# A change to a kernel

A Trainium2 kernel in raw Bass. Each change is traced through the code before it is run; then its result is given, and at the end why.

## The inputs

From the reference program:

~~~python
kernel_name = 'mk_cond_resid_d4_seqx_r8_958dd9'
~~~

The reference program's inputs, by name, type and shape:

~~~text
x: float32 [128, 32, 256]
itok_B_1_198: int32 [128]
itok_Bx257_0_4111: int32 [128, 257]
itok_B_37_3939: int32 [128]
itok_B_0_6: int32 [128]
itok_B_0_7: int32 [128]
fside_8xS_0: float32 [8, 32]
L0_cond_weights: float32 [200, 32, 32]
L1_cond_Wq: float32 [256, 256]
L1_cond_Wk: float32 [128, 256]
L1_cond_Wv: float32 [128, 256]
L1_cond_Wo: float32 [256, 256]
L1_cond_q_norm_scale: float32 [32]
L1_cond_k_norm_scale: float32 [32]
L1_cond_k_blocks: float32 [4112, 4, 16, 32]
L1_cond_v_blocks: float32 [4112, 4, 16, 32]
L2_cond_W: float32 [256, 256]
L2_cond_A: float32 [8, 16, 256]
L2_cond_Bm: float32 [8, 256, 16]
L2_cond_scalings: float32 [8]
L3_cond_weights: float32 [8, 32, 32]
~~~

## The kernel

This version passes the check below. Parts that the changes do not touch are left out, as marked.

~~~python
import numpy as np
import concourse.bass as bass
from concourse import mybir
from contextlib import ExitStack
F32 = mybir.dt.float32
I32 = mybir.dt.int32
ALU = mybir.AluOpType
ACT = mybir.ActivationFunctionType
AX = mybir.AxisListType
P = 128
B, T, D = 128, 32, 256
ROWS = B * T
BPT = P // T
TILES = ROWS // P
G, GSZ, HD = 4, 2, 32
H = G * GSZ
QK = (H + G) * HD
KV = G * HD
BLK = 16
NBLK = 257
CACHE = 4112
WINDOW = 128
SCALE = 256.0 ** -0.5
EPS = 1e-6
THETA = 10000.0
ROW_G = BLK * HD
ROW_B = G * ROW_G
WS = 3
NW = B * WS
RS = 11
RSP = 12
KEYS = RS * BLK
KC = KEYS // 2
PH = 4
PB = B // PH
PROWS = PB * T
UROWS = PROWS // 2
OFFS = WINDOW + BLK - 2
BIG = 1 << 20
NEG = -1.0e30
RANK = 16
NAD = P // RANK
TP = NBLK + 15
LAG = 3
STEPS = PB + LAG + 1
UNIT_AT = PB // 2 + LAG + 2
PIECES = {0: ("y", 0), 1: ("y", 1), 3: ("lo", 0)}
# ... lines 48 to 50 left out
TWO_PI_HI = 6.28125
TWO_PI_LO = float(2 * np.pi - 6.28125)
MAGIC = 12582912.0
PI = float(np.float32(3.1415925))
INV_FREQ = (np.float32(1.0) / np.float32(THETA) ** (np.arange(HD // 2, dtype=np.float32) / np.float32(HD // 2))).astype(np.float32)
def build(nc, a, dbg=None):
    ctx = ExitStack()
    with ctx:
        def sb(name, shape, dt=F32):
            return ctx.enter_context(nc.sbuf_tensor(name, shape, dt))
        def sem(name):
            return ctx.enter_context(nc.semaphore(name))
        def dram(name, shape, dt=F32):
            return nc.dram_tensor(name, shape, dt, kind="Internal").ap()
# ... lines 65 to 76 left out
        merged_k = dram("merged_k", [NW, ROW_B])
        merged_v = dram("merged_v", [NW, ROW_B])
        merged_v_by_head = merged_v.rearrange("n (g e) -> (n g) e", g=G)
        k_slots = dram("k_slots", [2, B * RSP], I32)
        v_slots = dram("v_slots", [2, B * G * RSP], I32)
# ... lines 82 to 97 left out
        gain = sb("gain", [P, H + G, HD])
        mask_wide = sb("mask_wide", [P, KEYS + OFFS])
        mask_at = sb("mask_at", [1, B], I32)
        eps_t = sb("eps_t", [P, 1])
        slot_idx = sb("slot_idx", [P, PH, 2 * 3 + 2 * RSP], I32)
# ... lines 103 to 106 left out
        own_any = sb("own_any", [P, WS * BLK], I32)
# ... lines 108 to 110 left out
        row_new = arena[:, 0:12288].rearrange("p (s e) -> p s e", s=WS * BLK)
        blk_k = arena[:, 12288:18432].rearrange("p (j e) -> p j e", j=WS)
        blk_v = arena[:, 18432:24576].rearrange("p (j e) -> p j e", j=WS)
# ... lines 114 to 156 left out
        r_int = sb("r_int", [P, 2 * RSP + 2 * G * RSP], I32)
        n_idx_bc = sb("n_idx_bc", [P, B], I32)
        ring = sb("ring", [P, 8032])
        def cut(at, n):
            return ring[:, at:at + n]
        PAIR = 2 * P
        xt = [cut(512 * s, 512).rearrange("p (i d) -> p i d", i=2) for s in range(2)]
        w0_bd = [cut(1024 + 256 * s, 256).rearrange("p (i n) -> p i n", i=2) for s in range(2)]
        x1t = [cut(1536 + 512 * s, 512).rearrange("p (c r) -> p c r", c=2) for s in range(2)]
        sq = [cut(2560 + 512 * s, 512) for s in range(2)]
        nrm, gained, rot_c, rot_s = (cut(3584 + 512 * n, 512) for n in range(4))
        kv_o = [cut(5632 + 512 * s, 512).rearrange("p (i n) -> p i n", i=2) for s in range(2)]
        q_o = kv_o
        qt = [cut(6656 + 512 * s, 512).rearrange("p (h r) -> p h r", h=GSZ) for s in range(2)]
        ssum = [cut(7680 + 16 * s, 16) for s in range(2)]
        rstd = [cut(7712 + 16 * s, 16) for s in range(2)]
        rtmp = [cut(7744 + 16 * s, 16) for s in range(2)]
# ... lines 174 to 181 left out
        SR, PR = 2, 4
# ... lines 183 to 198 left out
        bank = [ctx.enter_context(nc.psum_tensor(f"bank{i}", [P, 512], F32)) for i in range(8)]
# ... lines 200 to 207 left out
        S = {n: sem(n) for n in names}
        block = ctx.enter_context(nc.Block())
        PAIRS = TILES // 2
        def rounds(eng, do, last):
            def static(r):
                do(r, r % 2, lambda lo, hi=99: lo <= r < hi)
            for r in range(4):
                static(r)
            with eng.Fori(2, PAIRS // 2) as turn:
                for s in range(2):
                    do(2 * turn + s, s, lambda lo, hi=99: True)
            for r in range(PAIRS, last):
                static(r)
        def phases(eng, do):
            do(0, False, True)
            with eng.Fori(1, PH - 1) as ph:
                do(ph, True, True)
            do(PH - 1, True, False)
        def hold(eng):
            eng.sem_inc(S["held"], 1)
        @block.sync
        def _(sp):
# ... lines 230 to 258 left out
            sp.dma_start(b3_nat[:, :], b3_by_b.rearrange("(i j) d -> i (j d)", j=BPT)).then_inc(S["wgath_back"], 16)
            sp.wait_ge(S["dve_tab"], 1)
            sp.dma_start(writer_keys.rearrange("(b j) -> b j", j=WS), wkey).then_inc(S["keys_out"], 16)
            sp.wait_ge(S["keys_out"], 16)
            sp.dma_start(wkey_bc, writer_keys.rearrange("(o w) -> o w", o=1).broadcast_to([P, NW])).then_inc(S["keys_back"], 16)
            def pair_at(n):
                return bass.ds(n * PAIR if isinstance(n, int) else sp.snap(n * PAIR), PAIR)
            def a1(r, s, on):
                if on(0, PAIRS):
                    here = pair_at(r)
                    if on(2):
                        sp.wait_ge(S["l0_done"], r - 1)
                    hold(sp)
                    sp.dma_start(xt[s], x_rows[here, :].rearrange("(i p) d -> p i d", p=P)
                                 ).then_inc(S[f"xt_in{s}"], 16)
                if on(1, PAIRS + 1):
                    here = pair_at(r - 1)
                    sp.wait_ge(S["x1_ready"], r)
                    hold(sp)
                    sp.dma_start(x1_T.rearrange("c p r -> p c r")[:, :, here], x1t[1 - s]
                                 ).then_inc(S[f"x1_out{1 - s}"], 16)
                if on(3, PAIRS + 3):
                    here = pair_at(r - 3)
                    sp.wait_ge(S["rows_ready"], r - 2)
                    sp.wait_ge(S["v_copied"], r - 2)
                    hold(sp)
                    sp.dma_start(new_rows[here, :].rearrange("(i p) d -> p i d", p=P), kv_o[1 - s]
                                 ).then_inc(S[f"rows_out{1 - s}"], 16)
            rounds(sp, a1, PAIRS + 3)
            sp.wait_ge(S["dve_tab"], 2)
            for n in range(2):
                sp.dma_start(k_slots[n].rearrange("(b e) -> b e", e=RSP), r_int[:, RSP * n:RSP * n + RSP]).then_inc(S["slots_out"], 16)
                sp.dma_start(v_slots[n].rearrange("(b e) -> b e", e=G * RSP),
                             r_int[:, 24 + 48 * n:24 + 48 * n + 48]).then_inc(S["slots_out"], 16)
            sp.wait_ge(S["slots_out"], 64)
            for n in range(2):
                sp.dma_start(slot_idx[:, :, 3 * n:3 * n + 3],
                             k_slots[n].rearrange("(h p u) -> p h u", p=P, u=3)).then_inc(S["slots_back"], 16)
                sp.dma_start(slot_idx[:, :, 6 + RSP * n:6 + RSP * n + RSP],
                             v_slots[n].rearrange("(h p r) -> p h r", p=P, r=RSP)).then_inc(S["slots_back"], 16)
            for s in range(2):
                sp.wait_ge(S[f"x1_out{s}"], 16 * (PAIRS // 2))
            def a2(r, s, on):
                if on(0, PAIRS):
                    here = pair_at(r)
                    if on(2):
                        sp.wait_ge(S["q_done"], r - 1)
                    else:
                        sp.wait_ge(S["kv_done"], PAIRS)
                    hold(sp)
                    sp.dma_start(x1t[s], x1_T.rearrange("c p r -> p c r")[:, :, here]
                                 ).then_inc(S[f"x1_in{s}"], 16)
                if on(3, PAIRS + 3):
                    here = pair_at(r - 3)
                    sp.wait_ge(S["qt_ready"], r - 2)
                    hold(sp)
                    sp.dma_start(q_T.rearrange("h p r -> p h r")[:, :, here], qt[1 - s]
                                 ).then_inc(S[f"qt_out{1 - s}"], 16)
            rounds(sp, a2, PAIRS + 3)
            sp.wait_ge(S["merged_done"], 1)
            sp.dma_start(merged_k.rearrange("(b j) e -> b j e", j=WS), blk_k).then_inc(S["merged_out"], 16)
            sp.wait_ge(S["merged_done"], 2)
            sp.dma_start(merged_v.rearrange("(b j) e -> b j e", j=WS), blk_v).then_inc(S["merged_out"], 16)
            for s in range(2):
                sp.wait_ge(S[f"qt_out{s}"], 16 * (PAIRS // 2))
            def store(ph, i):
                sp.wait_ge(S["l3_moved"], 8 * ph + i + 1)
                sp.dma_start(out_rows[bass.ds(ph * PROWS + i * P, P), :], o_t[i % 2]).then_inc(S[f"out_done{i % 2}"], 16)
            def load_q(ph, half):
                sp.dma_start(qT_ph[:, :, half * UROWS:(half + 1) * UROWS],
                             q_T.rearrange("h p r -> p h r")[:, :, bass.ds(ph * PROWS + half * UROWS, UROWS)]).then_inc(S[f"q_in{half}"], 16)
            def load_x1(ph, half):
                sp.dma_start(xT_ph[:, :, half * UROWS:(half + 1) * UROWS],
                             x1_T.rearrange("c p r -> p c r")[:, :, bass.ds(ph * PROWS + half * UROWS, UROWS)]
                             ).then_inc(S[f"x1_unit{half}"], 16)
# ... lines 334 to 356 left out
        def _(pool):
            g = nc.gpsimd
            steps = [0]
            def link(ins):
                ins.then_inc(S["pool_step"], 1)
                steps[0] += 1
                pool.wait_ge(S["pool_step"], steps[0])
# ... lines 364 to 405 left out
            pool.wait_ge(S["pool_step"], steps[0])
            g.memset(cols[:, 15:16], 0.0).then_inc(S["pool_const"], 1)
            pool.wait_ge(S["wgath_back"], 16 * 9)
            def a1(r, s, on):
                if on(0, PAIRS):
                    if on(2):
                        pool.wait_ge(S["l0_done"], r - 1)
                    for i in range(2):
                        g.tensor_tensor(w0_bd[s][:, i, :].rearrange("p (j d) -> p j d", j=BPT),
                                        w0_all[:, bass.ds(r * 2 + i, 1), :].broadcast_to([P, BPT, T]),
                                        same_b[:, :, None].broadcast_to([P, BPT, T]), op=ALU.mult).then_inc(S["bd0_ready"], 1)
                    pool.wait_ge(S["bd0_ready"], 3 * r + 2)
                    g.tensor_tensor(w0_bd[s], w0_bd[s], ident[:, None, :].broadcast_to([P, 2, P]), op=ALU.add
                                    ).then_inc(S["bd0_ready"], 1)
            rounds(pool, a1, PAIRS)
            pool.wait_ge(S["own_known"], 1)
            for j in range(WS):
                for dst, src in ((blk_k, k_by_block), (blk_v, v_by_block)):
                    g.indirect_dma_start(dst[:, j, :], None, src, bass.IndirectOffsetOnAxis(ap=w_idx[:, j:j + 1], axis=0),
                                         bounds_check=CACHE - 1, oob_is_err=False).then_inc(S["blk_in"], 16)
            g.memset(arena[:, 0:12288], 0.0).then_inc(S["new_zero"], 1)
            pool.wait_ge(S["new_zero"], 1)
            for s in range(2):
                pool.wait_ge(S[f"rows_out{s}"], 16 * (PAIRS // 2))
            for n in range(WS * BLK):
                g.indirect_dma_start(row_new[:, n, :], None, new_rows, bass.IndirectOffsetOnAxis(ap=own_idx[:, n:n + 1], axis=0),
                                     bounds_check=ROWS - 1, oob_is_err=False).then_inc(S["rows_in"], 16)
            pool.wait_ge(S["slots_back"], 64)
            pool.wait_ge(S["merged_out"], 32)
            def gather(n, i):
                done = ("orig_in", "merged_in")[n]
                if i < 3:
                    g.indirect_dma_start(k_raw[:, i].rearrange("p g o d -> p (g o d)"), None, (k_by_block, merged_k)[n],
                                         bass.IndirectOffsetOnAxis(ap=slot_now[:, 3 * n + i:3 * n + i + 1], axis=0),
                                         bounds_check=(CACHE, NW)[n] - 1, oob_is_err=False).then_inc(S[done], 16)
                else:
                    r = i - 3
                    c = 6 + RSP * n + r
                    g.indirect_dma_start(v_raw[:, ROW_G * r:ROW_G * (r + 1)], None, (v_by_head, merged_v_by_head)[n],
                                         bass.IndirectOffsetOnAxis(ap=slot_now[:, c:c + 1], axis=0),
                                         bounds_check=(CACHE, NW)[n] * G - 1, oob_is_err=False).then_inc(S[done], 16)
            NG = 3 + RS
            g.tensor_copy(slot_now[:, :], slot_idx[:, 0, :]).then_inc(S["slots_now"], 1)
            pool.wait_ge(S["slots_now"], 1)
            for n in range(2):
                for i in range(NG):
                    gather(n, i)
                pool.wait_ge(S["orig_in"], 16 * NG)
            def spread_w3(ph, i):
                g.tensor_tensor(w3_bd[i % 4].rearrange("p (j d) -> p j d", j=BPT),
                                w3_all[:, bass.ds(ph * 8 + i, 1), :].broadcast_to([P, BPT, T]),
                                same_b[:, :, None].broadcast_to([P, BPT, T]), op=ALU.mult).then_inc(S["bd3_ready"], 1)
                pool.wait_ge(S["bd3_ready"], 16 * ph + 2 * i + 1)
                g.tensor_tensor(w3_bd[i % 4], w3_bd[i % 4], ident[:, :], op=ALU.add).then_inc(S["bd3_ready"], 1)
            def phase(ph, later, more):
                for b in range(PB + 1):
# ... lines 462 to 509 left out
        NWT = len(wtr)
        @block.tensor
        def _(pe):
# ... lines 513 to 520 left out
            pe.wait_ge(S["wgath_back"], 16 * 9)
            pe.wait_ge(S["wtr_moved"], NWT)
            nc.tensor.transpose(bank[6][:, 0:TILES], b3_nat[:, :], ident[0:TILES, 0:TILES]).then_inc(S["wtr_done"], 1)
            def a1(r, s, on):
                if on(0, PAIRS):
                    if on(2):
                        pe.wait_ge(S["x1_ready"], r - 1)
                    pe.wait_ge(S["bd0_ready"], 3 * r + 3)
                    pe.wait_ge(S[f"xt_in{s}"], 16 + 8 * (r - s))
                    for i in range(2):
                        for c in range(2):
                            last = mm(bank[s][:, c * PAIR + i * P:c * PAIR + i * P + P], xt[s][:, i, c * P:c * P + P],
                                      w0_bd[s][:, i, :], start=True, stop=True)
                    last.then_inc(S["l0_done"], 1)
                if on(1, PAIRS + 1):
                    pe.wait_ge(S["x1_ready"], r)
                    if on(3):
                        pe.wait_ge(S["dve_a"], 6 * (r - 2))
                        pe.wait_ge(S["v_copied"], r - 2)
                    for i in range(2):
                        for c in range(2):
                            last = mm(bank[3 - s][:, i * 256:i * 256 + 256], x1t[1 - s][:, c, i * P:i * P + P],
                                      wqkv[:, c, D:2 * D], start=c == 0, stop=c == 1)
                    last.then_inc(S["kv_done"], 1)
            rounds(pe, a1, PAIRS + 1)
            def a2(r, s, on):
                if on(0, PAIRS):
                    pe.wait_ge(S[f"x1_in{s}"], 16 + 8 * (r - s))
                    if on(2):
                        pe.wait_ge(S["dve_q"], 6 * (r - 1))
                    for i in range(2):
                        for c in range(2):
                            last = mm(bank[4 + s][:, i * 256:i * 256 + 256], x1t[s][:, c, i * P:i * P + P],
                                      wqkv[:, c, 0:D], start=c == 0, stop=c == 1)
                    last.then_inc(S["q_done"], 1)
                if on(2, PAIRS + 2):
                    pe.wait_ge(S["q_ready"], r - 1)
                    if on(4):
                        pe.wait_ge(S["qt_ready"], r - 3)
                    for h in range(GSZ):
                        for i in range(2):
                            last = nc.tensor.transpose(bank[6 + s][:, h * PAIR + i * P:h * PAIR + i * P + P],
                                                       q_o[s][:, i, h * P:h * P + P], ident[:, :])
                    last.then_inc(S["qtr_done"], 1)
            rounds(pe, a2, PAIRS + 2)
            def finish(w, piece, first):
                unit, half = w
                r0 = UROWS * half
                what, q = piece
                if what == "y":
                    if q == 0:
                        pe.wait_ge(S["o_moved"], 2 * unit + 2)
                        if not first:
                            pe.wait_ge(S["lo_moved"], unit)
                            pe.wait_ge(S["x3_moved"], 4 * unit)
                    for h in range(GSZ):
                        last = mm(bank[5 + q][:, :], woT[:, h, q * P:q * P + P], oT_ph[:, h, r0:r0 + UROWS],
                                  start=h == 0, stop=h == GSZ - 1)
                    last.then_inc(S["y_done"], 1)
                elif what == "lo":
                    pe.wait_ge(S["y_moved"], 2 * unit + 2)
                    for c in range(2):
                        last = mm(bank[5][:, :], aT[:, c, :], xT_ph[:, c, r0:r0 + UROWS], start=c == 0, stop=c == 1)
                    last.then_inc(S["lo_done"], 1)
                elif what == "x3":
                    pe.wait_ge(S["lo_moved"], unit + 1)
                    if q or not first:
                        pe.wait_ge(S["x3_moved"], 4 * unit + q)
                    rr = slice(r0 + q * P, r0 + q * P + P)
                    for c in range(2):
                        mm(bank[6][:, 0:D], xT_ph[:, c, rr], wT[:, c, :], start=c == 0, stop=False)
                    mm(bank[6][:, 0:D], low[:, q * P:q * P + P], bT[:, :], start=False, stop=True).then_inc(S["x3_done"], 1)
                else:
                    pe.wait_ge(S["x3_moved"], 4 * unit + q + 1)
                    pe.wait_ge(S["bd3_ready"], 8 * unit + 2 * q + 2)
                    if q or not first:
                        pe.wait_ge(S["l3_moved"], 4 * unit + q)
                    mm(bank[7][:, 0:D], w3_bd[q], x3[q % 2], start=True, stop=True).then_inc(S["l3_done"], 1)
# ... lines 599 to 601 left out
                def v_transposes(count):
                    for n in range(vt[0], vt[0] + count):
                        c, d4 = n // 8, n % 8
                        if n >= 2:
                            pe.wait_ge(S["vtr_moved"], 16 * ph + n - 1)
                        for d in range(4):
                            dd = 4 * d4 + d
                            last = nc.tensor.transpose(bank[2 + n % 2][0:KC, d * P:d * P + P],
                                                       v_raw[:, c * KC * HD + dd:(c + 1) * KC * HD:HD], ident[:, :])
                        last.then_inc(S["vtr_done"], 1)
                    vt[0] += count
# ... lines 613 to 671 left out
        def _(dve):
            v = nc.vector
            steps = [0]
            def link(ins):
                ins.then_inc(S["dve_pre"], 1)
                steps[0] += 1
                dve.wait_ge(S["dve_pre"], steps[0])
# ... lines 679 to 741 left out
            v.tensor_scalar(wkey[:, 2:3], wkey[:, 2:3], -1.0, None, ALU.add).then_inc(S["dve_tab"], 1)
# ... lines 743 to 768 left out
            def normed_heads(ps, heads, rs, gain_t, at, chain, base):
                n = 2 * heads * HD
                v4 = lambda t: t[:, 0:n].rearrange("p (i h d) -> p i h d", i=2, d=HD)
                v.tensor_tensor(v4(nrm), ps, rs.rearrange("p (i h) -> p i h", i=2)[:, :, :, None].broadcast_to([P, 2, heads, HD]),
                                op=ALU.mult).then_inc(S[chain], 1)
                dve.wait_ge(S[chain], base + 2)
                v.tensor_tensor(v4(gained), v4(nrm), gain_t[:, None].broadcast_to([P, 2, heads, HD]), op=ALU.mult
                                ).then_inc(S[chain], 1)
                dve.wait_ge(S[chain], base + 3)
                v.tensor_tensor(v4(rot_c), v4(gained), cos2[:, at, :][:, :, None, :].broadcast_to([P, 2, heads, HD]),
                                op=ALU.mult).then_inc(S[chain], 1)
                for half in range(2):
                    o, m = half * 16, 16 - half * 16
                    v.tensor_tensor(v4(rot_s)[:, :, :, o:o + 16], v4(gained)[:, :, :, m:m + 16],
                                    sin2[:, at, o:o + 16][:, :, None, :].broadcast_to([P, 2, heads, 16]), op=ALU.mult
                                    ).then_inc(S[chain], 1)
            dve.wait_ge(S["act_pre"], 4)
            def a1(r, s, on):
                if on(1, PAIRS + 1):
                    dve.wait_ge(S["sq_done"], r)
                    v.reduce_sum(ssum[1 - s][:, 0:2 * G], sq[1 - s][:, 0:2 * KV].rearrange("p (h d) -> p h d", d=HD), axis=AX.X
                                 ).then_inc(S["ms_done"], 1)
                if on(2, PAIRS + 2):
                    base = 6 * (r - 2)
                    dve.wait_ge(S["sqrt_done"], r - 1)
                    if on(3):
                        dve.wait_ge(S["rows_ready"], r - 2)
                    v.reciprocal(rstd[s][:, 0:2 * G], rtmp[s][:, 0:2 * G]).then_inc(S["dve_a"], 1)
                    dve.wait_ge(S["dve_a"], base + 1)
                    normed_heads(bank[2 + s][:, :].rearrange("p (i h d) -> p i h d", i=2, d=HD)[:, :, 0:G, :], G, rstd[s][:, 0:2 * G],
                                 gain[:, H:H + G, :], bass.ds((r - 2) * 2, 2), "dve_a", base)
                    dve.wait_ge(S["dve_a"], base + 6)
                    if on(4):
                        dve.wait_ge(S[f"rows_out{s}"], 8 * (r - 2 - s))
                    v.tensor_tensor(kv_o[s][:, :, 0:KV], rot_c[:, 0:2 * KV].rearrange("p (i n) -> p i n", i=2),
                                    rot_s[:, 0:2 * KV].rearrange("p (i n) -> p i n", i=2), op=ALU.add).then_inc(S["rows_ready"], 1)
            rounds(dve, a1, PAIRS + 2)
            for r in range(RSP):
# ... lines 807 to 812 left out
            for n, t in enumerate((r_a, r_b)):
                link(v.tensor_copy(r_int[:, RSP * n:RSP * n + RSP].rearrange("p (q u) -> p q u", u=3),
                                   t.rearrange("p (u q) -> p q u", u=3)))
                for g in range(G):
                    link(v.tensor_scalar(r_int[:, 24 + 48 * n + RSP * g:24 + 48 * n + RSP * g + RSP], t, float(G), float(g),
                                         ALU.mult, ALU.add))
            v.engine_nop().then_inc(S["dve_tab"], 1)
            def a2(r, s, on):
                if on(0, PAIRS):
                    dve.wait_ge(S["qsq_done"], r + 1)
                    v.reduce_sum(ssum[s][:, 0:2 * H], sq[s].rearrange("p (h d) -> p h d", d=HD), axis=AX.X
                                 ).then_inc(S["qms_done"], 1)
                if on(1, PAIRS + 1):
                    t, base = 1 - s, 6 * (r - 1)
                    dve.wait_ge(S["qsqrt_done"], r)
                    if on(2):
                        dve.wait_ge(S["q_ready"], r - 1)
                    else:
                        dve.wait_ge(S["rows_ready"], PAIRS)
                    v.reciprocal(rstd[t], rtmp[t]).then_inc(S["dve_q"], 1)
                    dve.wait_ge(S["dve_q"], base + 1)
                    normed_heads(bank[4 + t][:, :].rearrange("p (i h d) -> p i h d", i=2, d=HD), H, rstd[t],
                                 gain[:, 0:H, :], bass.ds((r - 1) * 2, 2), "dve_q", base)
                    dve.wait_ge(S["dve_q"], base + 6)
                    if on(3):
                        dve.wait_ge(S["qtr_done"], r - 2)
                    elif on(1, 2):
                        for n in range(2):
                            dve.wait_ge(S[f"rows_out{n}"], 16 * (PAIRS // 2))
                    v.tensor_tensor(q_o[t].rearrange("p i n -> p (i n)"), rot_c, rot_s, op=ALU.add).then_inc(S["q_ready"], 1)
            rounds(dve, a2, PAIRS + 1)
            dve.wait_ge(S["blk_in"], 16 * 6)
            dve.wait_ge(S["rows_in"], 16 * WS * BLK)
            for kv, blk in enumerate((blk_k, blk_v)):
                for j in range(WS):
                    out = blk[:, j, :].rearrange("p (g o d) -> p g o d", g=G, o=BLK)
                    data = row_new[:, j * BLK:(j + 1) * BLK, kv * KV:(kv + 1) * KV].rearrange("p o (g d) -> p g o d", g=G)
                    for g in range(G):
                        link(v.copy_predicated(out[:, g], own_any[:, j * BLK:(j + 1) * BLK, None].broadcast_to([P, BLK, HD]), data[:, g]))
                v.engine_nop().then_inc(S["merged_done"], 1)
            def finish(w, piece, first):
                unit, half, batch0, turn = w
                r0 = UROWS * half
                what, q = piece
                if what == "y":
                    dve.wait_ge(S[f"x1_unit{half}"], 16 * turn)
                    dve.wait_ge(S["y_done"], 2 * unit + q + 1)
                    v.tensor_tensor(xT_ph[:, q, r0:r0 + UROWS], bank[5 + q][:, :], xT_ph[:, q, r0:r0 + UROWS],
                                    op=ALU.add).then_inc(S["y_moved"], 1)
                elif what == "lo":
                    dve.wait_ge(S["lo_done"], unit + 1)
                    if not first:
                        dve.wait_ge(S["x3_done"], 4 * unit)
                    v.tensor_tensor(low[:, :].rearrange("p (b t) -> p b t", t=T),
                                    bank[5][:, :].rearrange("p (b t) -> p b t", t=T),
                                    adapt[:, bass.ds(batch0, 16)][:, :, None].broadcast_to([P, 16, T]),
                                    op=ALU.mult).then_inc(S["lo_moved"], 1)
            def phase(ph, later, more):
                def expand(q4):
                    if q4 % 4 == 0:
                        dve.wait_ge(S[f"q_in{q4 // 4}"], 16 * (ph + 1))
                    if q4 >= 2:
                        dve.wait_ge(S["s_done"], ph * PB + BPT * (q4 - 1))
                    for g in range(G):
                        last = v.tensor_scalar(
                            q_bd[q4 % 2][:, :, g, :].rearrange("p b (h t) -> p b h t", h=GSZ),
                            qT_ph[:, :, P * q4:P * q4 + P].rearrange("p h (b t) -> p b h t", b=BPT),
                            head_scale[:, g:g + 1], None, ALU.mult)
                    last.then_inc(S["qbd_ready"], 1)
# ... lines 882 to 952 left out
        def _(act):
            s_ = nc.scalar
            act.wait_ge(S["angles_ready"], 2)
            s_.activation(sin2[:, :, 0:16], turn_b, ACT.Sin, scale=-1.0).then_inc(S["act_pre"], 1)
            s_.activation(sin2[:, :, 16:32], turn_b, ACT.Sin).then_inc(S["act_pre"], 1)
            for half in range(2):
                s_.activation(cos2[:, :, 16 * half:16 * half + 16], turn_c, ACT.Sin).then_inc(S["act_pre"], 1)
            def a1(r, s, on):
                t = 1 - s
                if on(0, PAIRS):
                    act.wait_ge(S["l0_done"], r + 1)
                    if on(2):
                        act.wait_ge(S["kv_done"], r - 1)
                        act.wait_ge(S[f"x1_out{s}"], 8 * (r - s))
                    s_.activation(x1t[s].rearrange("p c r -> p (c r)"), bank[s][:, :], ACT.Copy).then_inc(S["x1_ready"], 1)
                if on(1, PAIRS + 1):
                    act.wait_ge(S["kv_done"], r)
                    if on(3):
                        act.wait_ge(S["ms_done"], r - 2)
                    ps = bank[2 + t][:, :].rearrange("p (i n) -> p i n", i=2)
                    s_.activation(sq[t][:, 0:2 * KV].rearrange("p (i n) -> p i n", i=2), ps[:, :, 0:KV], ACT.Square
                                  ).then_inc(S["sq_done"], 1)
                    if on(3):
                        act.wait_ge(S[f"rows_out{t}"], 8 * (r - 1 - t))
                    s_.activation(kv_o[t][:, :, KV:2 * KV], ps[:, :, KV:2 * KV], ACT.Copy).then_inc(S["v_copied"], 1)
                    act.wait_ge(S["ms_done"], r)
                    if on(3):
                        act.wait_ge(S["dve_a"], 6 * (r - 2))
                    s_.activation(rtmp[t][:, 0:2 * G], ssum[t][:, 0:2 * G], ACT.Sqrt, scale=1.0 / HD, bias=eps_t[:, 0:1]
                                  ).then_inc(S["sqrt_done"], 1)
            rounds(act, a1, PAIRS + 1)
            def a2(r, s, on):
                if on(0, PAIRS):
                    act.wait_ge(S["q_done"], r + 1)
                    if on(2):
                        act.wait_ge(S["qms_done"], r - 1)
                    else:
                        act.wait_ge(S["ms_done"], PAIRS)
                    s_.activation(sq[s], bank[4 + s][:, :], ACT.Square).then_inc(S["qsq_done"], 1)
                    act.wait_ge(S["qms_done"], r + 1)
                    if on(2):
                        act.wait_ge(S["dve_q"], 6 * (r - 1))
                    else:
                        act.wait_ge(S["dve_a"], 6 * PAIRS)
                    s_.activation(rtmp[s], ssum[s], ACT.Sqrt, scale=1.0 / HD, bias=eps_t[:, 0:1]).then_inc(S["qsqrt_done"], 1)
                if on(2, PAIRS + 2):
                    act.wait_ge(S["qtr_done"], r - 1)
                    if on(4):
                        act.wait_ge(S[f"qt_out{s}"], 8 * (r - 2 - s))
                    s_.activation(qt[s].rearrange("p h r -> p (h r)"), bank[6 + s][:, :], ACT.Copy).then_inc(S["qt_ready"], 1)
            rounds(act, a2, PAIRS + 2)
            def finish(w, piece, first):
                unit, q0 = w
                what, q = piece
                if what == "x3":
                    act.wait_ge(S["x3_done"], 4 * unit + q + 1)
                    if q > 1 or not first:
                        act.wait_ge(S["l3_done"], 4 * unit + q - 1)
                    s_.activation(x3[q % 2], bank[6][:, 0:D], ACT.Copy).then_inc(S["x3_moved"], 1)
                elif what == "l3":
                    act.wait_ge(S["l3_done"], 4 * unit + q + 1)
                    if q > 1 or not first:
                        act.wait_ge(S[f"out_done{q % 2}"], 32 * unit + 16 * (q // 2))
                    s_.activation(o_t[q % 2], bank[7][:, 0:D], ACT.Identity, bias=b3_all[:, bass.ds(q0 + q, 1)]
                                  ).then_inc(S["l3_moved"], 1)
# ... lines 1018 to 1051 left out
_INS = ["x", "itok_B_1_198", "itok_Bx257_0_4111", "itok_B_37_3939", "itok_B_0_6", "itok_B_0_7", "fside_8xS_0",
# ... lines 1053 to 1055 left out
def kernel(**inputs):
# ... lines 1057 to 1062 left out
    for name in _INS:
        arr = _np.ascontiguousarray(inputs[name])
        arrays[f"in_{name}"] = arr
        aps[name] = nc.dram_tensor(f"in_{name}", arr.shape, _mybir.dt.from_np(arr.dtype), kind="ExternalInput").ap()
    aps["out"] = nc.dram_tensor("out", (B, T, D), _mybir.dt.float32, kind="ExternalOutput").ap()
# ... lines 1068 to 1071 left out
~~~

## The check

Each version is built for the chip and then run in the instruction-level simulator with its race detector on. The run must end, and the outputs must be finite and agree with the reference within bounds. A version can fail by a data race, a semaphore race, a deadlock, NaN or inf, wrong values, a read of memory that it has not written, or a refusal by the build. The simulator fills memory that was never written with NaN and refuses most reads of bytes that still belong to an earlier tile.

## Change 1, to the kernel above

~~~diff
--- before.py
+++ after.py
@@ -208,15 +208,18 @@
         S = {n: sem(n) for n in names}
         block = ctx.enter_context(nc.Block())
         PAIRS = TILES // 2
-        def rounds(eng, do, last):
+        SPLIT = PAIRS - 4
+        def rounds(eng, do, last, between=None):
             def static(r):
-                do(r, r % 2, lambda lo, hi=99: lo <= r < hi)
+                do(r, r % 4, lambda lo, hi=99: lo <= r < hi)
             for r in range(4):
                 static(r)
-            with eng.Fori(2, PAIRS // 2) as turn:
-                for s in range(2):
-                    do(2 * turn + s, s, lambda lo, hi=99: True)
-            for r in range(PAIRS, last):
+            with eng.Fori(1, SPLIT // 4) as turn:
+                for s in range(4):
+                    do(4 * turn + s, s, lambda lo, hi=99: True)
+            if between:
+                between()
+            for r in range(SPLIT, last):
                 static(r)
         def phases(eng, do):
             do(0, False, True)
@@ -263,7 +266,8 @@
             sp.dma_start(wkey_bc, writer_keys.rearrange("(o w) -> o w", o=1).broadcast_to([P, NW])).then_inc(S["keys_back"], 16)
             def pair_at(n):
                 return bass.ds(n * PAIR if isinstance(n, int) else sp.snap(n * PAIR), PAIR)
-            def a1(r, s, on):
+            def a1(r, s4, on):
+                s = s4 % 2
                 if on(0, PAIRS):
                     here = pair_at(r)
                     if on(2):
@@ -285,20 +289,10 @@
                     sp.dma_start(new_rows[here, :].rearrange("(i p) d -> p i d", p=P), kv_o[1 - s]
                                  ).then_inc(S[f"rows_out{1 - s}"], 16)
             rounds(sp, a1, PAIRS + 3)
-            sp.wait_ge(S["dve_tab"], 2)
-            for n in range(2):
-                sp.dma_start(k_slots[n].rearrange("(b e) -> b e", e=RSP), r_int[:, RSP * n:RSP * n + RSP]).then_inc(S["slots_out"], 16)
-                sp.dma_start(v_slots[n].rearrange("(b e) -> b e", e=G * RSP),
-                             r_int[:, 24 + 48 * n:24 + 48 * n + 48]).then_inc(S["slots_out"], 16)
-            sp.wait_ge(S["slots_out"], 64)
-            for n in range(2):
-                sp.dma_start(slot_idx[:, :, 3 * n:3 * n + 3],
-                             k_slots[n].rearrange("(h p u) -> p h u", p=P, u=3)).then_inc(S["slots_back"], 16)
-                sp.dma_start(slot_idx[:, :, 6 + RSP * n:6 + RSP * n + RSP],
-                             v_slots[n].rearrange("(h p r) -> p h r", p=P, r=RSP)).then_inc(S["slots_back"], 16)
             for s in range(2):
                 sp.wait_ge(S[f"x1_out{s}"], 16 * (PAIRS // 2))
-            def a2(r, s, on):
+            def a2(r, s4, on):
+                s = s4 % 2
                 if on(0, PAIRS):
                     here = pair_at(r)
                     if on(2):
@@ -315,10 +309,6 @@
                     sp.dma_start(q_T.rearrange("h p r -> p h r")[:, :, here], qt[1 - s]
                                  ).then_inc(S[f"qt_out{1 - s}"], 16)
             rounds(sp, a2, PAIRS + 3)
-            sp.wait_ge(S["merged_done"], 1)
-            sp.dma_start(merged_k.rearrange("(b j) e -> b j e", j=WS), blk_k).then_inc(S["merged_out"], 16)
-            sp.wait_ge(S["merged_done"], 2)
-            sp.dma_start(merged_v.rearrange("(b j) e -> b j e", j=WS), blk_v).then_inc(S["merged_out"], 16)
             for s in range(2):
                 sp.wait_ge(S[f"qt_out{s}"], 16 * (PAIRS // 2))
             def store(ph, i):
@@ -406,7 +396,8 @@
             pool.wait_ge(S["pool_step"], steps[0])
             g.memset(cols[:, 15:16], 0.0).then_inc(S["pool_const"], 1)
             pool.wait_ge(S["wgath_back"], 16 * 9)
-            def a1(r, s, on):
+            def a1(r, s4, on):
+                s = s4 % 2
                 if on(0, PAIRS):
                     if on(2):
                         pool.wait_ge(S["l0_done"], r - 1)
@@ -430,8 +421,21 @@
             for n in range(WS * BLK):
                 g.indirect_dma_start(row_new[:, n, :], None, new_rows, bass.IndirectOffsetOnAxis(ap=own_idx[:, n:n + 1], axis=0),
                                      bounds_check=ROWS - 1, oob_is_err=False).then_inc(S["rows_in"], 16)
+            pool.wait_ge(S["dve_tab"], 2)
+            for n in range(2):
+                pool.dma_start(k_slots[n].rearrange("(b e) -> b e", e=RSP), r_int[:, RSP * n:RSP * n + RSP]).then_inc(S["slots_out"], 16)
+                pool.dma_start(v_slots[n].rearrange("(b e) -> b e", e=G * RSP),
+                             r_int[:, 24 + 48 * n:24 + 48 * n + 48]).then_inc(S["slots_out"], 16)
+            pool.wait_ge(S["slots_out"], 64)
+            for n in range(2):
+                pool.dma_start(slot_idx[:, :, 3 * n:3 * n + 3],
+                             k_slots[n].rearrange("(h p u) -> p h u", p=P, u=3)).then_inc(S["slots_back"], 16)
+                pool.dma_start(slot_idx[:, :, 6 + RSP * n:6 + RSP * n + RSP],
+                             v_slots[n].rearrange("(h p r) -> p h r", p=P, r=RSP)).then_inc(S["slots_back"], 16)
+            for n, (dst, blk) in enumerate(((merged_k, blk_k), (merged_v, blk_v))):
+                pool.wait_ge(S["merged_done"], n + 1)
+                pool.dma_start(dst.rearrange("(b j) e -> b j e", j=WS), blk).then_inc(S["merged_out"], 16)
             pool.wait_ge(S["slots_back"], 64)
-            pool.wait_ge(S["merged_out"], 32)
             def gather(n, i):
                 done = ("orig_in", "merged_in")[n]
                 if i < 3:
@@ -447,10 +451,13 @@
             NG = 3 + RS
             g.tensor_copy(slot_now[:, :], slot_idx[:, 0, :]).then_inc(S["slots_now"], 1)
             pool.wait_ge(S["slots_now"], 1)
-            for n in range(2):
-                for i in range(NG):
-                    gather(n, i)
-                pool.wait_ge(S["orig_in"], 16 * NG)
+            for i in range(NG):
+                gather(0, i)
+            pool.wait_ge(S["orig_in"], 16 * NG)
+            pool.wait_ge(S["merged_out"], 32)
+            for i in range(NG):
+                gather(1, i)
+            pool.wait_ge(S["qtr_done"], PAIRS)
             def spread_w3(ph, i):
                 g.tensor_tensor(w3_bd[i % 4].rearrange("p (j d) -> p j d", j=BPT),
                                 w3_all[:, bass.ds(ph * 8 + i, 1), :].broadcast_to([P, BPT, T]),
@@ -521,7 +528,8 @@
             pe.wait_ge(S["wgath_back"], 16 * 9)
             pe.wait_ge(S["wtr_moved"], NWT)
             nc.tensor.transpose(bank[6][:, 0:TILES], b3_nat[:, :], ident[0:TILES, 0:TILES]).then_inc(S["wtr_done"], 1)
-            def a1(r, s, on):
+            def a1(r, s4, on):
+                s = s4 % 2
                 if on(0, PAIRS):
                     if on(2):
                         pe.wait_ge(S["x1_ready"], r - 1)
@@ -534,23 +542,27 @@
                     last.then_inc(S["l0_done"], 1)
                 if on(1, PAIRS + 1):
                     pe.wait_ge(S["x1_ready"], r)
-                    if on(3):
-                        pe.wait_ge(S["dve_a"], 6 * (r - 2))
-                        pe.wait_ge(S["v_copied"], r - 2)
+                    if on(4):
+                        pe.wait_ge(S["dve_a"], 6 * (r - 4) + 1)
+                        pe.wait_ge(S["v_copied"], r - 3)
                     for i in range(2):
                         for c in range(2):
-                            last = mm(bank[3 - s][:, i * 256:i * 256 + 256], x1t[1 - s][:, c, i * P:i * P + P],
+                            last = mm(bank[2 + (s4 - 1) % 4][:, i * 256:i * 256 + 256], x1t[1 - s][:, c, i * P:i * P + P],
                                       wqkv[:, c, D:2 * D], start=c == 0, stop=c == 1)
                     last.then_inc(S["kv_done"], 1)
             rounds(pe, a1, PAIRS + 1)
-            def a2(r, s, on):
+            def a2(r, s4, on):
+                s = s4 % 2
                 if on(0, PAIRS):
                     pe.wait_ge(S[f"x1_in{s}"], 16 + 8 * (r - s))
-                    if on(2):
-                        pe.wait_ge(S["dve_q"], 6 * (r - 1))
+                    if on(4):
+                        pe.wait_ge(S["dve_q"], 6 * (r - 4) + 2)
+                    else:
+                        pe.wait_ge(S["dve_a"], 6 * (PAIRS - 4 + r) + 2)
+                        pe.wait_ge(S["v_copied"], PAIRS - 3 + r)
                     for i in range(2):
                         for c in range(2):
-                            last = mm(bank[4 + s][:, i * 256:i * 256 + 256], x1t[s][:, c, i * P:i * P + P],
+                            last = mm(bank[2 + s4][:, i * 256:i * 256 + 256], x1t[s][:, c, i * P:i * P + P],
                                       wqkv[:, c, 0:D], start=c == 0, stop=c == 1)
                     last.then_inc(S["q_done"], 1)
                 if on(2, PAIRS + 2):
@@ -783,7 +795,8 @@
                                     sin2[:, at, o:o + 16][:, :, None, :].broadcast_to([P, 2, heads, 16]), op=ALU.mult
                                     ).then_inc(S[chain], 1)
             dve.wait_ge(S["act_pre"], 4)
-            def a1(r, s, on):
+            def a1(r, s4, on):
+                s = s4 % 2
                 if on(1, PAIRS + 1):
                     dve.wait_ge(S["sq_done"], r)
                     v.reduce_sum(ssum[1 - s][:, 0:2 * G], sq[1 - s][:, 0:2 * KV].rearrange("p (h d) -> p h d", d=HD), axis=AX.X
@@ -795,7 +808,7 @@
                         dve.wait_ge(S["rows_ready"], r - 2)
                     v.reciprocal(rstd[s][:, 0:2 * G], rtmp[s][:, 0:2 * G]).then_inc(S["dve_a"], 1)
                     dve.wait_ge(S["dve_a"], base + 1)
-                    normed_heads(bank[2 + s][:, :].rearrange("p (i h d) -> p i h d", i=2, d=HD)[:, :, 0:G, :], G, rstd[s][:, 0:2 * G],
+                    normed_heads(bank[2 + (s4 - 2) % 4][:, :].rearrange("p (i h d) -> p i h d", i=2, d=HD)[:, :, 0:G, :], G, rstd[s][:, 0:2 * G],
                                  gain[:, H:H + G, :], bass.ds((r - 2) * 2, 2), "dve_a", base)
                     dve.wait_ge(S["dve_a"], base + 6)
                     if on(4):
@@ -817,39 +830,41 @@
                     link(v.tensor_scalar(r_int[:, 24 + 48 * n + RSP * g:24 + 48 * n + RSP * g + RSP], t, float(G), float(g),
                                          ALU.mult, ALU.add))
             v.engine_nop().then_inc(S["dve_tab"], 1)
-            def a2(r, s, on):
-                if on(0, PAIRS):
-                    dve.wait_ge(S["qsq_done"], r + 1)
-                    v.reduce_sum(ssum[s][:, 0:2 * H], sq[s].rearrange("p (h d) -> p h d", d=HD), axis=AX.X
+            def a2(r, s4, on):
+                s = s4 % 2
+                if on(1, PAIRS + 1):
+                    dve.wait_ge(S["qsq_done"], r)
+                    v.reduce_sum(ssum[1 - s][:, 0:2 * H], sq[1 - s].rearrange("p (h d) -> p h d", d=HD), axis=AX.X
                                  ).then_inc(S["qms_done"], 1)
-                if on(1, PAIRS + 1):
-                    t, base = 1 - s, 6 * (r - 1)
-                    dve.wait_ge(S["qsqrt_done"], r)
-                    if on(2):
-                        dve.wait_ge(S["q_ready"], r - 1)
+                if on(2, PAIRS + 2):
+                    base = 6 * (r - 2)
+                    dve.wait_ge(S["qsqrt_done"], r - 1)
+                    if on(3):
+                        dve.wait_ge(S["q_ready"], r - 2)
                     else:
                         dve.wait_ge(S["rows_ready"], PAIRS)
-                    v.reciprocal(rstd[t], rtmp[t]).then_inc(S["dve_q"], 1)
+                    v.reciprocal(rstd[s], rtmp[s]).then_inc(S["dve_q"], 1)
                     dve.wait_ge(S["dve_q"], base + 1)
-                    normed_heads(bank[4 + t][:, :].rearrange("p (i h d) -> p i h d", i=2, d=HD), H, rstd[t],
-                                 gain[:, 0:H, :], bass.ds((r - 1) * 2, 2), "dve_q", base)
+                    normed_heads(bank[2 + (s4 - 2) % 4][:, :].rearrange("p (i h d) -> p i h d", i=2, d=HD), H, rstd[s],
+                                 gain[:, 0:H, :], bass.ds((r - 2) * 2, 2), "dve_q", base)
                     dve.wait_ge(S["dve_q"], base + 6)
-                    if on(3):
-                        dve.wait_ge(S["qtr_done"], r - 2)
-                    elif on(1, 2):
+                    if on(4):
+                        dve.wait_ge(S["qtr_done"], r - 3)
+                    elif on(2, 3):
                         for n in range(2):
                             dve.wait_ge(S[f"rows_out{n}"], 16 * (PAIRS // 2))
-                    v.tensor_tensor(q_o[t].rearrange("p i n -> p (i n)"), rot_c, rot_s, op=ALU.add).then_inc(S["q_ready"], 1)
-            rounds(dve, a2, PAIRS + 1)
-            dve.wait_ge(S["blk_in"], 16 * 6)
-            dve.wait_ge(S["rows_in"], 16 * WS * BLK)
-            for kv, blk in enumerate((blk_k, blk_v)):
-                for j in range(WS):
-                    out = blk[:, j, :].rearrange("p (g o d) -> p g o d", g=G, o=BLK)
-                    data = row_new[:, j * BLK:(j + 1) * BLK, kv * KV:(kv + 1) * KV].rearrange("p o (g d) -> p g o d", g=G)
-                    for g in range(G):
-                        link(v.copy_predicated(out[:, g], own_any[:, j * BLK:(j + 1) * BLK, None].broadcast_to([P, BLK, HD]), data[:, g]))
-                v.engine_nop().then_inc(S["merged_done"], 1)
+                    v.tensor_tensor(q_o[s].rearrange("p i n -> p (i n)"), rot_c, rot_s, op=ALU.add).then_inc(S["q_ready"], 1)
+            def merge():
+                dve.wait_ge(S["blk_in"], 16 * 6)
+                dve.wait_ge(S["rows_in"], 16 * WS * BLK)
+                for kv, blk in enumerate((blk_k, blk_v)):
+                    for j in range(WS):
+                        out = blk[:, j, :].rearrange("p (g o d) -> p g o d", g=G, o=BLK)
+                        data = row_new[:, j * BLK:(j + 1) * BLK, kv * KV:(kv + 1) * KV].rearrange("p o (g d) -> p g o d", g=G)
+                        for g in range(G):
+                            link(v.copy_predicated(out[:, g], own_any[:, j * BLK:(j + 1) * BLK, None].broadcast_to([P, BLK, HD]), data[:, g]))
+                    v.engine_nop().then_inc(S["merged_done"], 1)
+            rounds(dve, a2, PAIRS + 2, merge)
             def finish(w, piece, first):
                 unit, half, batch0, turn = w
                 r0 = UROWS * half
@@ -957,8 +972,14 @@
             s_.activation(sin2[:, :, 16:32], turn_b, ACT.Sin).then_inc(S["act_pre"], 1)
             for half in range(2):
                 s_.activation(cos2[:, :, 16 * half:16 * half + 16], turn_c, ACT.Sin).then_inc(S["act_pre"], 1)
-            def a1(r, s, on):
-                t = 1 - s
+            def a1(r, s4, on):
+                s = s4 % 2
+                if on(2, PAIRS + 2):
+                    act.wait_ge(S["ms_done"], r - 1)
+                    if on(4):
+                        act.wait_ge(S["dve_a"], 6 * (r - 4) + 1)
+                    s_.activation(rtmp[s][:, 0:2 * G], ssum[s][:, 0:2 * G], ACT.Sqrt, scale=1.0 / HD, bias=eps_t[:, 0:1]
+                                  ).then_inc(S["sqrt_done"], 1)
                 if on(0, PAIRS):
                     act.wait_ge(S["l0_done"], r + 1)
                     if on(2):
@@ -969,32 +990,31 @@
                     act.wait_ge(S["kv_done"], r)
                     if on(3):
                         act.wait_ge(S["ms_done"], r - 2)
-                    ps = bank[2 + t][:, :].rearrange("p (i n) -> p i n", i=2)
-                    s_.activation(sq[t][:, 0:2 * KV].rearrange("p (i n) -> p i n", i=2), ps[:, :, 0:KV], ACT.Square
+                    ps = bank[2 + (s4 - 1) % 4][:, :].rearrange("p (i n) -> p i n", i=2)
+                    s_.activation(sq[1 - s][:, 0:2 * KV].rearrange("p (i n) -> p i n", i=2), ps[:, :, 0:KV], ACT.Square
                                   ).then_inc(S["sq_done"], 1)
-                    if on(3):
-                        act.wait_ge(S[f"rows_out{t}"], 8 * (r - 1 - t))
-                    s_.activation(kv_o[t][:, :, KV:2 * KV], ps[:, :, KV:2 * KV], ACT.Copy).then_inc(S["v_copied"], 1)
-                    act.wait_ge(S["ms_done"], r)
-                    if on(3):
-                        act.wait_ge(S["dve_a"], 6 * (r - 2))
-                    s_.activation(rtmp[t][:, 0:2 * G], ssum[t][:, 0:2 * G], ACT.Sqrt, scale=1.0 / HD, bias=eps_t[:, 0:1]
-                                  ).then_inc(S["sqrt_done"], 1)
-            rounds(act, a1, PAIRS + 1)
-            def a2(r, s, on):
+                if on(2, PAIRS + 2):
+                    ps = bank[2 + (s4 - 2) % 4][:, :].rearrange("p (i n) -> p i n", i=2)
+                    if on(4):
+                        act.wait_ge(S[f"rows_out{s}"], 8 * (r - 2 - s))
+                    s_.activation(kv_o[s][:, :, KV:2 * KV], ps[:, :, KV:2 * KV], ACT.Copy).then_inc(S["v_copied"], 1)
+            rounds(act, a1, PAIRS + 2)
+            def a2(r, s4, on):
+                s = s4 % 2
+                if on(2, PAIRS + 2):
+                    act.wait_ge(S["qms_done"], r - 1)
+                    if on(4):
+                        act.wait_ge(S["dve_q"], 6 * (r - 4) + 1)
+                    else:
+                        act.wait_ge(S["dve_a"], 6 * PAIRS)
+                    s_.activation(rtmp[s], ssum[s], ACT.Sqrt, scale=1.0 / HD, bias=eps_t[:, 0:1]).then_inc(S["qsqrt_done"], 1)
                 if on(0, PAIRS):
                     act.wait_ge(S["q_done"], r + 1)
                     if on(2):
                         act.wait_ge(S["qms_done"], r - 1)
                     else:
                         act.wait_ge(S["ms_done"], PAIRS)
-                    s_.activation(sq[s], bank[4 + s][:, :], ACT.Square).then_inc(S["qsq_done"], 1)
-                    act.wait_ge(S["qms_done"], r + 1)
-                    if on(2):
-                        act.wait_ge(S["dve_q"], 6 * (r - 1))
-                    else:
-                        act.wait_ge(S["dve_a"], 6 * PAIRS)
-                    s_.activation(rtmp[s], ssum[s], ACT.Sqrt, scale=1.0 / HD, bias=eps_t[:, 0:1]).then_inc(S["qsqrt_done"], 1)
+                    s_.activation(sq[s], bank[2 + s4][:, :], ACT.Square).then_inc(S["qsq_done"], 1)
                 if on(2, PAIRS + 2):
                     act.wait_ge(S["qtr_done"], r - 1)
                     if on(4):
~~~

### Trace

1. The hunks, in order (PAIRS = 32 // 2 = 16, SPLIT = 12).
- `rounds`: static rounds 0-3, `Fori(1, 3)` of four rounds (r = 4..11), `between()`, static 12..last; passes `s4 = r % 4`.
- SP: `s = s4 % 2`; slot DMAs (`slots_out`, `slots_back`) and `merged_k`/`merged_v` stores removed.
- Pool: takes those DMAs; the `merged_out` wait moves between `gather(0)` and `gather(1)`; new wait `qtr_done >= 16`.
- PE a1: KV output to `bank[2 + (s4 - 1) % 4]`; waits `dve_a >= 6*(r-4)+1`, `v_copied >= r-3` under `on(4)`.
- PE a2: Q output to `bank[2 + s4]`; new `dve_q`, `dve_a`, `v_copied` waits.
- DVE a1: reads `bank[2 + (s4 - 2) % 4]`.
- DVE a2: one round later; `merge` runs as `between`.
- ACT a1: Sqrt moves to the head of the round; the V copy moves to round pair + 2.
- ACT a2: Sqrt moves likewise; Square reads `bank[2 + s4]`.

2. The loop. Inside `Fori` every `on` is True, so r = 4..11 must satisfy every range. The highest lower bound is 4, the lowest upper bound 16. `elif on(2, 3)` is shadowed by `if on(4)`. Closed.

3. Bank indices. Pair p is written by PE a1 at r = p + 1 into `bank[2 + p % 4]`. ACT squares it at r = p + 1 with `(s4 - 1) % 4`. ACT copies V and DVE normalises at r = p + 2 with `(s4 - 2) % 4`. All name the same bank: pair 0 bank 2, pair 7 bank 5, pair 15 bank 5. In a2 PE writes pair r to `bank[2 + s4]` and DVE reads it at r + 2. Indices agree.

4. PE a1 overwriting a bank. At round r PE writes pair r-1 over pair r-5. DVE increments `dve_a` six times per pair: reciprocal (base+1), the `nrm` multiply that reads PSUM (base+2), then four more. Pair r-5 has base 6(r-5). The wait `6*(r-4)+1` is 6(r-5)+7, past all six. At r = 5: wait 7 against the 2 needed for pair 0. At r = 16: wait 73, pair 11's read is count 68. `v_copied >= r-3` covers pair r-4. The "+1" looks short but is a pair ahead of need. Can it be met? At r = 4, `dve_a >= 1` needs `sqrt_done >= 1`, from ACT round 2, which needs `ms_done >= 1`. None of this needs PE round 4. Closed.

5. PE a2. For r < 4 the previous user is KV pair 12 + r: `dve_a >= 6*(12+r)+2` is its PSUM read, `v_copied >= 13+r` its V copy, and the Square precedes both through `ms_done` and `sqrt_done`. At r = 3: 92 of 96 and 16 of 16. For r >= 4, `dve_q >= 6*(r-4)+2` is pair r-4's read. Exact.

6. `rtmp`, `ssum`, `sq`. ACT Sqrt at round r handles pair r-2 in slot s. It waits `ms_done >= r-1`, its reduce, and `dve_a >= 6*(r-4)+1`, the reciprocal of pair r-4 that read `rtmp[s]`. DVE's reduce at r writes `ssum[1-s]` for pair r-1; the Sqrt of pair r-3 read it. DVE round r-1 waited `sqrt_done >= r-2`, which is that Sqrt. `sq[1-s]` is guarded by `ms_done >= r-2`. In a2 the same holds with `qsqrt_done` and `qms_done`; the first a2 reduces follow DVE's a1 wait `sqrt_done >= 16`. Closed.

7. `kv_o`. The V copy of pair r-2 waits `rows_out{s} >= 8*(r-2-s)`: at r = 4, 16, the store of pair 0; at r = 17, 112, the store of pair 13. SP's store at round r waits `v_copied >= r-2`, pair r-3, as before. The first `q_o[0]` write at r = 2 waits for both `rows_out` at 128, which also covers `q_o[1]` at r = 3. Later writes wait `qtr_done >= r-3`, the transpose of pair r-4.

8. Two engines on one bank. In the old code ACT ran Square, V copy, then Sqrt for a pair, and DVE waited `sqrt_done` before `normed_heads`. The Sqrt's increment therefore came after both ACT reads of the bank. Is DVE's read still behind the V copy? New ACT round 2 issues:
- Sqrt of pair 0, `sqrt_done` = 1;
- after `l0_done >= 3`, `kv_done >= 1`, `x1_out0 >= 16`, the `x1t` copy;
- after `kv_done >= 2`, Square of pair 1 on bank 3;
- `s_.activation(kv_o[s][:, :, KV:2 * KV], ps[:, :, KV:2 * KV], ACT.Copy)` on bank 2.

DVE round 2 waits `sq_done >= 2` for its reduce, which is the Square just before that copy. It then waits `sqrt_done >= 1` (already met), runs the reciprocal, waits `dve_a >= 1`, and reads `bank[2]`, heads `0:G` of each half, columns 0:128 and 256:384. ACT reads columns 128:256 and 384:512 of bank 2, all 128 partitions.

DVE after ACT? DVE a1 never waits on `v_copied`; its waits are `sq_done`, `sqrt_done`, `rows_ready`, `dve_a`, `rows_out`. `rows_out{s} >= 8*(r-2-s)` stands after the PSUM read and names pair r-4. ACT after DVE? The copy at r = 2 has no wait; from r = 4 it waits only `rows_out{s}` for pair r-4. The `dve_a` wait at the head of ACT's round concerns pair r-4 too. Both reads are released by the same Square, so nothing orders them. The Trainium skill, "PSUM — Partial Sum Buffer", states that two engines on one bank and quadrant collide even read against read and at disjoint columns, with wrong data for readers. The pair recurs every round: r = 8 on bank 4, r = 17 on bank 5. This is an unordered PSUM bank conflict.

9. a2 for the same fault. ACT's only read of the Q bank is the Square; DVE's read of pair r-2 follows `qsqrt_done >= r-1`, which follows the reduce and so the Square. Meanwhile ACT squares pair r in another bank. Clean.

10. Pool and merge. `merge` at DVE a2 between rounds 11 and 12 waits `blk_in` and `rows_in`, which Pool issues before waiting `dve_tab >= 2`; DVE raises that before a2. No cycle. The Pool DMAs copy I32 to I32 and F32 to F32, SBUF and DRAM only, which the GpSimd queue allows. `gather(0)` now starts without `merged_out`; it writes `k_raw` and `v_raw`. SP also loses its `merged_done` waits before `load_q` and `load_x1`, though `qt_out` at 128 needs DVE rounds after the merge. Whether `k_raw`, `v_raw` or `qT_ph` share bytes with `blk_k`/`blk_v` is in lines left out of kernel and phase, so it is not judged.

11. Weighing. Overwrite guards, counts and liveness close in steps 2-7, 9 and 10. The fault of step 8 is structural: ACT's V copy and DVE's `nrm` multiply read bank 2 with no ordering at a1 round 2, before any merge or gather code runs. Nothing printed makes the build refuse. The forecast is a data race reported as a PSUM bank conflict; a pass would need the detector to ignore two unordered readers of one bank.

Verdict before the run: it fails with a data race (chance of passing: 17 in 100).

### Result

The version failed with a data race.

~~~text
PsumBankConflict: PSUM bank conflict (core 0): DVE READ(bank2) and the earlier Activation READ(bank2) both use PSUM bank 2, partitions 0-31, and nothing orders them: the earlier instruction is Activation instruction #11 and engine DVE is only synchronized with Activation instructions through #10.
Prior Instruction I-9306 : ACT Activation out=[dt.float32@ring_set+5760:[[8032, 128], [256, 2], [1, 128]]] in=[dt.float32@bank2_set+128:[[512, 128], [256, 2], [1, 128]], 0, 1, 0] func=ActivationFunctionType.Copy  update:S[v_copied]++1
Current Instruction I-6655 : DVE TensorTensor wait:S[dve_a]>=1 out=[dt.float32@ring_set+3584:[[8032, 128], [1, 256]]] in=[dt.float32@bank2_set:[[512, 128], [256, 2], [1, 128]], dt.float32@ring_set+7712:[[8032, 128], [1, 8], [0, 32]]] op=AluOpType.mult  update:S[dve_a]++1
~~~

## Trying a fix

Step 8 found this fault. Activation I-9306, instruction #11, is the bank-2 V copy raising `v_copied`; DVE I-6655 is the `nrm` multiply. `sqrt_done` and `sq_done` order DVE only through #10. It needs `v_copied >= r - 1` before reading.

~~~diff
--- before.py
+++ after.py
@@ -805,4 +805,5 @@
                     base = 6 * (r - 2)
                     dve.wait_ge(S["sqrt_done"], r - 1)
+                    dve.wait_ge(S["v_copied"], r - 1)
                     if on(3):
                         dve.wait_ge(S["rows_ready"], r - 2)
~~~

At DVE round r, `v_copied >= r - 1` covers pair r-2, the bank read next. That copy needs `rows_out` of pair r-4 and `kv_done >= r`; PE needs `dve_a` only through pair r-4, so no cycle forms. At r = 17 the wait is 16, the full total. The remaining risk is a hidden fault: early `gather(0)` may share bytes with `blk_k` or `blk_v`, and the phase code is left out. Chance of passing: 77 in 100.

The patched version passed the check.

The pass confirms that DVE's read of each pair's bank may follow the V copy without a deadlock; it does not confirm the chip, where the patched version was not run. The patch cures the fault. It gives up any overlap of that copy with DVE's bank read, and with the reciprocal, which reads only `rtmp`. The wait could stand after the reciprocal, or the copy could again precede ACT's Sqrt. The early `gather(0, i)` still rests on left-out lines.

## Why change 1 failed

The rule comes from the Trainium skill, "PSUM — Partial Sum Buffer": two engines on one bank and quadrant collide, even read against read at disjoint columns. Before the change the V copy stood ahead of the Sqrt of its pair, so DVE's wait on `sqrt_done` covered it. A chip would be harmed when the reads overlap, with an error status and wrong data for readers (not run).

The trace in hindsight. The forecast was right. Step 8 decided it: it named the bank, the round, the V copy, DVE's read and the Square that is DVE's last synchronisation with ACT.

Step 9, which clears `a2` of the same fault, holds as well: in `a2` ACT reads each Q bank only in the Square.

Step 10 rested on left-out lines and left open whether `k_raw`, `v_raw` or `qT_ph` share bytes with `blk_k`/`blk_v`. The patched version adds only one DVE wait in `a1`, so it keeps the early `gather(0, i)` and the dropped SP waits, and the check raised nothing there; this settles nothing for a chip. The recurrences on bank 4 (r = 8) and bank 5 (r = 17) recount correctly, but the failing run stopped at the first conflict and does not show them.

To carry over. When a change reorders one engine's instructions, list every PSUM access, read or write, that another engine's wait covered only because it stood before the incrementing instruction. Check that each is still ordered, by a wait on either engine, against the other engine's accesses to the same bank and quadrant, two reads at disjoint columns included.
